# A change to a kernel

A Trainium2 kernel in raw Bass. Each change is traced through the code before it is run; then its result is given, and at the end why.

## The inputs

From the reference program:

~~~python
kernel_name = 'mk_sandwich_d2_jaxref_r8_e1bb50'
~~~

The reference program's inputs, by name, type and shape:

~~~text
L0_attn_data: float32 [2, 1024, 128]
L0_attn_W_qkv: float32 [128, 3072]
L0_attn_b_qkv: float32 [3072]
L0_attn_W_out: float32 [1024, 128]
L0_attn_b_out: float32 [128]
L0_ffn_enc_W: float32 [128, 256]
L0_ffn_enc_b: float32 [256]
L0_ffn_s2c_W: float32 [256, 64]
L0_ffn_s2c_b: float32 [64]
L0_ffn_rW1: float32 [64, 64]
L0_ffn_rb1: float32 [64]
L0_ffn_rW2: float32 [64, 8]
L0_ffn_rb2: float32 [8]
L0_ffn_We1: float32 [8, 64, 128]
L0_ffn_be1: float32 [8, 128]
L0_ffn_We2: float32 [8, 128, 64]
L0_ffn_be2: float32 [8, 64]
L0_ffn_c2s_W: float32 [64, 256]
L0_ffn_c2s_b: float32 [256]
L0_ffn_dec_W: float32 [256, 128]
L0_ffn_dec_b: float32 [128]
L0_ffn_ln_g: float32 [128]
L0_ffn_ln_b: float32 [128]
L1_attn_w_qkv: float32 [384, 128]
L1_attn_b_qkv: float32 [384]
L1_attn_w_o: float32 [128, 128]
L1_attn_b_o: float32 [128]
L1_ffn_Wr: float32 [128, 8]
L1_ffn_W1: float32 [8, 128, 512]
L1_ffn_b1: float32 [8, 512]
L1_ffn_W2: float32 [8, 512, 128]
L1_ffn_b2: float32 [8, 128]
~~~

## The kernel

This version passes the check below. Parts that the changes do not touch are left out, as marked.

~~~python
from contextlib import ExitStack
import concourse.bass as bass
from concourse import mybir
F32 = mybir.dt.float32
F32R = mybir.dt.float32r
BF16 = mybir.dt.bfloat16
ALU = mybir.AluOpType
ACT = mybir.ActivationFunctionType
X = mybir.AxisListType.X
P = 128
EPS = 1e-5
BANK = 512
TILES = BANK // P
# ... lines 14 to 24 left out
def wait(eng, sem, value):
    if not (isinstance(value, int) and value <= 0):
        eng.wait_ge(sem, value)
class Chain:
    def __init__(self, eng, sem, before=0):
        self.eng, self.sem, self.before, self.n = eng, sem, before, 0
    def link(self, ins):
        ins.then_inc(self.sem, 1)
        self.n += 1
        self.eng.wait_ge(self.sem, self.before + self.n)
def embed(nc, m, s):
    with ExitStack() as ctx:
        stats = ctx.enter_context(nc.sbuf_tensor("em_stats", [P, TILES, 6], F32))
        mv = ctx.enter_context(nc.sbuf_tensor("em_mv", [P, 4, TILES, 2], F32))
        rstd = ctx.enter_context(nc.sbuf_tensor("em_rstd", [P, 4, TILES], F32))
        xn = ctx.enter_context(nc.sbuf_tensor("em_xn", [P, 4, TILES, P], F32))
        turned = [ctx.enter_context(nc.psum_tensor(f"em_turned{c}", [P, BANK], F32)) for c in range(4)]
# ... lines 42 to 102 left out
def attention(nc, m, s):
    with ExitStack() as ctx:
        def sb(name, shape, dt=F32):
            return ctx.enter_context(nc.sbuf_tensor(name, shape, dt))
# ... lines 107 to 226 left out
        def _(pe):
# ... lines 228 to 232 left out
            def project_qk(u, what, c, p, n):
# ... lines 234 to 239 left out
                nc.tensor.matmul(out[:, :], w_lo[:, j, :], m.xT_hi[:, cols], start=False, stop=True
                                 ).then_inc(s["shared_full"][u.bank(what, c)], 1)
            def project_v(u, j, n):
                out = take(u, "v", j)
                for t in range(TILES):
                    tok = n * 1024 + (j * TILES + t) * P
                    last = nc.tensor.matmul(out[:, t * P:(t + 1) * P], m.xT[:, tok:tok + P], w_v[:, :],
                                            start=True, stop=True)
                last.then_inc(s["shared_full"][u.bank("v", j)], 1)
            def find_maxima(u, slot, place, p, n):
# ... lines 250 to 258 left out
                nc.tensor.matmul(out[:, :], q_both[n][h][:, qt * P:(qt + 1) * P], k_hi[n][h][:, C[kc]],
                                 start=True, stop=True).then_inc(s["shared_full"][u.bank("max", i)], 1)
            def shift_row(u, h, c, p, n):
# ... lines 262 to 268 left out
                last.then_inc(s["shared_full"][u.bank(f"row{h}", c)], 1)
            def score(p, n, kt, h, prepared, between):
# ... lines 271 to 273 left out
                wait(pe, s["exp_done"][h], (p * 2 + n) * 8 + kt)
                for part, (w, q, start) in enumerate(((k_hi, q_both, True), (k_lo, q_shift, False))):
# ... lines 276 to 278 left out
                    if part == 1:
                        last.then_inc(s["scores_ready"][h], 1)
                    between(h * 2 + part)
            def weigh(p, n, kt, between):
                for h in range(2):
                    pe.wait_ge(s["exp_done"][h], (p * 2 + n) * 8 + kt + 1)
                if kt == 0:
                    wait(pe, s["raw_out_ready"], p * 2 + n)
                for c in range(2):
                    for h in range(2):
                        last = nc.tensor.matmul(pv[HALF[h], C[c]], v[n][:, kt, HALF[h]],
                                                probs[h][:, kt % RING, C[c]], start=kt == 0, stop=kt == 7)
                    if c == 1:
                        last.then_inc(s["weighed"], 1)
                    between(4 + 2 * c)
                    between(5 + 2 * c)
            def sum_rows(u, p, n):
                for h in range(2):
                    pe.wait_ge(s["keys_added"][h], (p * 2 + n + 1) * 7)
                for c in range(2):
# ... lines 299 to 302 left out
                    last.then_inc(s["shared_full"][u.bank("sum", c)], 1)
            def project_out(u, p, n):
                pe.wait_ge(s["w_out_loaded"], p * 16 + 16)
                pe.wait_ge(s["normalised"], p * 2 + n + 1)
                for c in range(2):
                    out = take(u, "proj", c)
                    nc.tensor.matmul(out[:, :], w_out[:, :], heads_out[:, C[c]], start=True, stop=True
                                     ).then_inc(s["shared_full"][u.bank("proj", c)], 1)
# ... lines 311 to 363 left out
        def _(act):
            def got(u, *name):
                act.wait_ge(s["shared_full"][u.bank(*name)], u.earlier(*name) + 1)
# ... lines 367 to 375 left out
            def shift_rows(u, h, n):
                r = SHIFT_ROW[h]
                for c in range(2):
                    ps = got(u, f"row{h}", c)
                    nc.scalar.copy(q_shift[n][h][r:r + 1, C[c]], ps[r:r + 1, :]
                                   ).then_inc(s["shared_free"][u.bank(f"row{h}", c)], 1)
            def fetch_sums(u, p, n):
                wait(act, s["sum_cols_ready"], (p * 2 + n) * 32)
                for c in range(2):
                    ps = got(u, "sum", c)
                    nc.scalar.copy(row_sum[:, C[c]], ps[:, :]).then_inc(s["shared_free"][u.bank("sum", c)], 1)
            def exponentials(p, n, kt, first):
                st = p * 2 + n
                for h in range(2):
                    act.wait_ge(s["scores_ready"][h], st * 8 + kt + 1)
                    if kt >= RING or not first:
                        act.wait_ge(s["weighed"], st * 8 + kt - RING + 1)
                        act.wait_ge(s["keys_added"][h], st * 7 + (max(kt - RING, 1) if kt >= RING else kt + RING - 7))
                    nc.scalar.activation(probs[h][:, kt % RING, :], scores[h][:, :], ACT.Exp,
                                         scale=HD ** -0.5).then_inc(s["exp_done"][h], 1)
            def fetch_out(p, n):
                st = p * 2 + n
                act.wait_ge(s["weighed"], st * 8 + 8)
                wait(act, s["normalised"], st)
# ... lines 400 to 432 left out
        def _(dve):
            def got(u, *name):
                dve.wait_ge(s["shared_full"][u.bank(*name)], u.earlier(*name) + 1)
                return shared[u.bank(*name)]
            def done(u, *name):
                dve.wait_ge(s["shared_free"][u.bank(*name)], u.earlier(*name) + 1)
            def remainders(u, what, p, n):
                j = "qk".index(what)
                for c in range(2):
# ... lines 442 to 448 left out
                    last.then_inc(s["shared_free"][u.bank(what, c)], 1)
            def values(u, n):
                bias = b_v[:, :].unsqueeze(1).broadcast_to([P, TILES, P])
                for j in range(2):
                    ps = got(u, "v", j)
                    nc.vector.tensor_tensor(v[n][:, j * TILES:(j + 1) * TILES, :],
                                            ps[:, :].rearrange("p (t d) -> p t d", t=TILES), bias, ALU.add
                                            ).then_inc(s["shared_free"][u.bank("v", j)], 1)
            def find_maxima(u, slot):
                for i in MAXIMA[slot]:
                    h, qt, kc = i // 16, i % 16 // 2, i % 2
                    ps = got(u, "max", i)
                    nc.vector.tensor_reduce(maxima[:, h, qt, kc:kc + 1], ps[:, :], X, ALU.max
                                            ).then_inc(s["shared_free"][u.bank("max", i)], 1)
# ... lines 463 to 467 left out
            def invert(p, n):
                st = p * 2 + n
                dve.wait_ge(s["sum_cols_ready"], st * 32 + 32)
                wait(dve, s["inv_stored"], st * 16)
# ... lines 472 to 478 left out
            def add_projection(u, n):
                for c in range(2):
                    ps = got(u, "proj", c)
                    y = m.yT[:, n * 1024 + c * BANK:n * 1024 + (c + 1) * BANK]
                    nc.vector.tensor_tensor(y, ps[:, :], y, ALU.add).then_inc(s["shared_free"][u.bank("proj", c)], 1)
# ... lines 484 to 512 left out
            nc.vector.memset(m.yT[:, :], 0.0).then_inc(s["yT_clear"], 1)
# ... lines 514 to 531 left out
        def _(pool):
# ... lines 533 to 544 left out
            def step(p, n, first=False):
                st = p * 2 + n
                for kt in range(1, 8):
                    for h in range(2):
                        pool.wait_ge(s["exp_done"][h], st * 8 + kt + 1)
# ... lines 550 to 553 left out
                        else:
                            pool.wait_ge(s["keys_added"][h], st * 7 + kt - 1)
                            a = key_sum[n][h][:, :]
                        nc.gpsimd.tensor_tensor(key_sum[n][h][:, :], a, probs[h][:, kt % RING, :], ALU.add
                                                ).then_inc(s["keys_added"][h], 1)
# ... lines 559 to 563 left out
class Norms:
# ... lines 565 to 568 left out
    def norm(self, src, out):
        nc, dve = self.nc, self.chain.eng
        nc.vector.memset(self.carrier[:, :], 0.0)
        for t, tile in enumerate(src):
            last = nc.vector.bn_stats(self.stats[:, t, :], tile)
        self.chain.link(last)
        nc.vector.memset(self.carrier[:, :], 0.0)
        for t in range(len(src)):
            last = nc.vector.bn_aggr(self.mv[:, t, :], self.stats[:, t, :])
        last.then_inc(self.var_ready, 1)
        self.done = self.done + 1
        dve.wait_ge(self.root_ready, self.done)
        self.chain.link(nc.vector.reciprocal(self.rstd[:, :], self.rstd[:, :]))
        made = []
        for t, tile in enumerate(src):
            made.append(nc.vector.tensor_scalar(out[:, t, :], tile, self.mv[:, t, 0:1], self.rstd[:, t:t + 1],
                                                ALU.subtract, ALU.mult))
        return made[TILES - 1::TILES]
# ... lines 587 to 593 left out
def pick_two(nc, ch, t, logits, bias, rank, weights_wanted, weights_ready, value):
# ... lines 595 to 603 left out
    def choose(values, best, chosen):
        ch.link(nc.vector.tensor_reduce(best[:, :], values, X, ALU.max))
        ch.link(nc.vector.tensor_tensor(t.score[:, :, :], values, wide(best), ALU.is_equal))
        ch.link(nc.vector.tensor_tensor(t.score[:, :, :], t.score[:, :, :], ranks, ALU.mult))
        ch.link(nc.vector.tensor_reduce(t.first[:, :], t.score[:, :, :], X, ALU.max))
        ch.link(nc.vector.tensor_tensor(chosen[:, :, :], t.score[:, :, :], wide(t.first), ALU.is_equal))
    choose(t.logit[:, :, :], t.best1, t.chosen1)
    ch.link(nc.vector.scalar_tensor_tensor(out=t.rest[:, :, :], in0=t.chosen1[:, :, :], scalar=LEAST,
                                           in1=t.logit[:, :, :], op0=ALU.mult, op1=ALU.add))
# ... lines 613 to 615 left out
    ch.link(nc.vector.tensor_tensor(t.chosen1[:, :, :], t.chosen1[:, :, :], wide(t.weight1), ALU.mult))
    ch.link(nc.vector.tensor_tensor(t.chosen2[:, :, :], t.chosen2[:, :, :], wide(t.weight2), ALU.mult))
    return nc.vector.tensor_tensor(t.gates[:, :, :], t.chosen1[:, :, :], t.chosen2[:, :, :], ALU.add)
def weigh_two(nc, act, t, weights_wanted, weights_ready, value):
    act.wait_ge(weights_wanted, value)
    nc.scalar.activation(t.weight1[:, :], t.gap[:, :], ACT.Sigmoid)
    nc.scalar.activation(t.weight2[:, :], t.gap[:, :], ACT.Sigmoid, scale=-1.0).then_inc(weights_ready, 1)
def tiles_of(a):
    return [a[:, t, :] for t in range(a.shape[1])]
# ... lines 625 to 630 left out
        sb(f"{name}_{what}", [P, tiles]) for what in ("best1", "best2", "first", "gap", "weight1", "weight2"))
    return g
# ... lines 633 to 640 stand in the diff
    w.r1_raw, w.e1_raw = sb("r1_raw", [P, M0]), sb("e1_raw", [P, EXPERTS, P])
    w.r2, w.e2 = sb("r2", [M0, EXPERTS]), sb("e2", [P, EXPERTS, M0])
# ... lines 643 to 651 left out
def load_ffn0_weights(sp, m, s):
    w = m.ffn0
    def load(dst, src):
        sp.dma_start(dst, src).then_inc(s["f0_loaded"], 16)
# ... lines 656 to 678 left out
def ffn0(nc, m, s):
    with ExitStack() as ctx:
        def sb(name, shape, dt=F32):
            return ctx.enter_context(nc.sbuf_tensor(name, shape, dt))
# ... lines 683 to 687 left out
        post = sb("post", [P, 2 * TILES, P])
        xn = sb("xn", [P, 2 * TILES, P])
        xT_hi, xT_lo = m.xT_hi, m.xT_lo
# ... lines 691 to 697 stand in the diff
        g = [gating_buffers(sb, f"g0_{p}", 2 * TILES) for p in range(2)]
        mixed = [sb(f"mixed0_{p}", [P, PAIR]) for p in range(2)]
        gate_rows = [sb(f"gate_rows{p}", [P, EXPERTS // 2, PAIR]) for p in range(2)]
        gates_dram = nc.dram_tensor("gates", [2, EXPERTS, PAIR], F32, kind="Internal").ap()
        hidden = [[sb(f"hidden0_{c}{j}", [P, BANK]) for j in range(2)] for c in range(2)]
        part = [m.yT[:, c * BANK:(c + 1) * BANK] for c in range(2)]
        def pb(name):
            return ctx.enter_context(nc.psum_tensor(name, [P, BANK], F32))
        turned = [pb(f"turned0_{c}") for c in range(2)]
        narrow = [pb(f"narrow0_{c}") for c in range(2)]
        hid = [pb(f"hid0_{c}") for c in range(2)]
# ... lines 709 to 714 stand in the diff
        ROWS = [slice(0, TILES), slice(TILES, 2 * TILES)]
        HALF = [slice(0, M0), slice(M0, P)]
        block = ctx.enter_context(nc.Block())
        @block.sync
        def _(sp):
# ... lines 720 to 722 left out
            for p in range(2):
                sp.wait_ge(s["f0_gates_T"], p * 2 + 2)
                sp.dma_start(gates_dram[p], gates_T[:, :]).then_inc(s["f0_gates_stored"], 16)
# ... lines 726 to 732 stand in the diff
            nc.gpsimd.memset(r1_lo[M0:P, :].bitcast(F32), 0.0).then_inc(s["f0_split"], 1)
            pool.wait_ge(s["f0_split"], 1)
            pool.wait_ge(s["f0_w_hi"], 1)
            for n, (lo, raw, hi) in enumerate(((enc_lo[:, :], w.enc_raw[:, :], enc_hi[:, :]),
                                               (r1_lo[0:M0, :], w.r1_raw[0:M0, :], r1_hi[0:M0, :]),
                                               (e1_lo[0:M0, :, :], w.e1_raw[0:M0, :, :], e1_hi[0:M0, :, :]))):
                nc.gpsimd.tensor_tensor(lo, raw, hi.bitcast(F32), ALU.subtract).then_inc(s["f0_split"], 1)
                if n < 2:
# ... lines 741 to 762 stand in the diff
                            pe.wait_ge(s["f0_xT_hi"], p * 2 + 2)
                        pe.wait_ge(s["f0_split"], 4)
                        for j in range(2):
                            cols, out = slice(j * P, (j + 1) * P), WIDE_FRONT[c][j][:, :]
                            nc.tensor.matmul(out, enc_hi[:, cols], xT_hi[:, COLS[c]], start=True, stop=False)
# ... lines 768 to 787 stand in the diff
                            j = c * TILES + t
# ... lines 789 to 813 stand in the diff
                            tok = c * BANK + t * P
                            for j in range(2):
# ... lines 816 to 826 stand in the diff
                                         ).then_inc(s["f0_q"], 1)
                    for c in range(2):
                        if c == 1:
                            pe.wait_ge(s["f0_qT"], p * 2 + 2)
                        for t in range(TILES):
                            tok = c * BANK + t * P
                            last = nc.tensor.matmul(WIDE_BACK[c][t // 2][:, (t % 2) * 256:(t % 2) * 256 + 256],
                                                    xT2[:, tok:tok + P],
# ... lines 835 to 838 left out
            def expert_hidden(p, k):
                c = k % 2
                for j in range(2):
                    e = k // 2 * 2 + j
                    wait(pe, s["f0_hidden"], (p * STEPS0 + k - 1) * 2 + j + 1)
                    nc.tensor.matmul(hid[j][:, :], e1_hi[:, e, :], cont[p][:, COLS[c]], start=True, stop=False)
                    nc.tensor.matmul(hid[j][:, :], e1_lo[:, e, :], cont[p][:, COLS[c]], start=False, stop=True
                                     ).then_inc(s["f0_hidden_sum"], 1)
            def expert_out(p, k):
                c = k % 2
                pe.wait_ge(s["f0_hidden"], (p * STEPS0 + k) * 2 + 2)
                wait(pe, s["f0_part"], p * STEPS0 + k - 1)
                for j in range(2):
# ... lines 852 to 927 stand in the diff
                        nc.scalar.activation(m.qT[:, tok:tok + BANK], narrow[c][:, :], ACT.Identity,
                                             bias=w.q_b[:, 0:1]).then_inc(s["f0_qT"], 1)
            def relu(p, k):
                c = k % 2
                for j in range(2):
                    e = k // 2 * 2 + j
                    act.wait_ge(s["f0_hidden_sum"], (p * STEPS0 + k) * 2 + j + 1)
# ... lines 935 to 958 stand in the diff
            norms = Norms(nc, ch, m.carrier, s["f0_var"], s["f0_root"], m.eps, stats, mv, rstd, 0)
            def x_of(p):
# ... lines 961 to 1011 stand in the diff
                            tile = p * 2 * TILES + 4 * c + 2 * j
                            nc.vector.tensor_tensor(m.kv[:, tile:tile + 2, :],
                                                    WIDE_BACK[c][j][:, :].rearrange("p (t d) -> p t d", t=2),
                                                    w.kv_b[:, :].unsqueeze(1).broadcast_to([P, 2, 2 * P]), ALU.add
                                                    ).then_inc(s["f0_kv_read"], 1)
# ... lines 1017 to 1023 stand in the diff
                                               ).then_inc(s["f0_part"], 1)
                if pair:
                    dve.wait_ge(s["f0_part"], p * STEPS0 + k + 1)
                    ins = nc.vector.tensor_tensor(mixed[p][:, COLS[c]], mixed[p][:, COLS[c]], part[c][:, :], ALU.add)
                    if pair < EXPERTS // 2 - 1:
# ... lines 1029 to 1049 stand in the diff
def linear_attention(nc, m, s):
    with ExitStack() as ctx:
# ... lines 1052 to 1056 left out
        turned = ctx.enter_context(nc.psum_tensor("wo_turned", [P, P], F32))
# ... lines 1058 to 1064 left out
        def _(pe):
# ... lines 1066 to 1071 left out
            nc.tensor.transpose(turned[:, :], w_ordered[:, :], m.ident[:, :]).then_inc(s["wo_turned"], 1)
# ... lines 1073 to 1102 left out
FRONT_LINKS = NORMS1 * 2 + GATE_LINKS + 3
EXPERT_LINKS = EXPERTS
TAIL_LINKS = 3
def ffn1(nc, m, s):
    with ExitStack() as ctx:
        def sb(name, shape, dt=F32):
            return ctx.enter_context(nc.sbuf_tensor(name, shape, dt))
# ... lines 1110 to 1115 left out
        post = sb("post1", [P, TILES, P])
        xn = sb("xn1", [P, TILES, P])
# ... lines 1118 to 1126 left out
        def pb(name, shape):
            return ctx.enter_context(nc.psum_tensor(name, shape, F32))
# ... lines 1129 to 1131 left out
        eout = [pb(f"eout1_{b}", [P, BANK]) for b in range(2)]
        turned_t = turned[:, :].rearrange("p (t d) -> p t d", t=TILES)
# ... lines 1134 to 1148 left out
        def _(pool):
            for dst, src in ((bo[:, :], m.inputs["b_o1"].partition_broadcast(P)), (wr[:, :], m.inputs["Wr"]), (b2[:, :], m.inputs["b2"])):
                pool.dma_start(dst, src).then_inc(s["f1_small_loaded"], 16)
# ... lines 1152 to 1157 left out
        def _(pe):
# ... lines 1159 to 1165 left out
            def turn_x(i):
# ... lines 1167 to 1170 left out
            def route(i):
# ... lines 1172 to 1175 left out
            def turn_gates(i):
# ... lines 1177 to 1186 left out
            def expert_hidden(i, k):
                e, c = k // HC, k % HC
                if k >= 4 or not (isinstance(i, int) and i == 0):
                    pe.wait_ge(s["f1_hidden"], i * STEPS + (k - 3))
                cols = slice(c * P, (c + 1) * P)
                nc.tensor.matmul(hid[c][:, :], w1_hi[:, e, cols], chunk_cols(m.xT_hi, i), start=True, stop=False)
                nc.tensor.matmul(hid[c][:, :], w1_hi[:, e, cols], chunk_cols(m.xT_lo, i), start=False, stop=False)
                nc.tensor.matmul(hid[c][:, :], w1_lo[:, e, cols], chunk_cols(m.xT_hi, i), start=False, stop=True
                                 ).then_inc(s["f1_hidden_sum"], 1)
            def expert_out(i, k):
                e, c = k // HC, k % HC
                pe.wait_ge(s["f1_hidden"], i * STEPS + (k + 1))
                if c == 0 and (e >= 2 or not (isinstance(i, int) and i == 0)):
                    pe.wait_ge(s["f1_part"], i * EXPERTS + (e - 1))
                for t in range(TILES):
                    last = nc.tensor.matmul(eout_t[e % 2][:, t, :], hidden[c][:, t * P:(t + 1) * P],
                                            m.w2[:, e, c, :], start=c == 0 and t == 0, stop=c == HC - 1,
                                            skip_group_check=True)
                last.then_inc(s["f1_eout"], 1)
            def experts(i, last=False):
                for k in range(STEPS):
                    e, c = k // HC, k % HC
                    if isinstance(i, int) and i == 0 and c == 0:
                        pe.wait_ge(s["w1_split"], e + 1)
                    if not last:
                        if (e, c) == (2, 0):
                            pe.wait_ge(s["f1_biased"], i + 1)
                            attended(i + 1)
                        if (e, c) == (5, 0):
                            turn_x(i + 1)
                        if (e, c) == (6, 0):
                            route(i + 1)
                    expert_hidden(i, k)
                    if k == 0:
                        turn_gates(i)
                    if k == 2:
                        bias(i)
                    if k >= 2:
                        expert_out(i, k - 2)
                for k in (STEPS - 2, STEPS - 1):
                    expert_out(i, k)
# ... lines 1228 to 1236 left out
        def _(act):
# ... lines 1238 to 1250 left out
            def experts(i, first=False, last=False):
                norms = norms_of(NORMS1 if first else i * (NORMS1 + 1) + (NORMS1 - 1))
                for k in range(STEPS):
                    e, c = k // HC, k % HC
                    act.wait_ge(s["f1_hidden_sum"], i * STEPS + (k + 1))
                    if k >= HC or not first:
                        act.wait_ge(s["f1_eout"], i * STEPS + (k - HC + 1))
                    nc.scalar.activation(hidden[c][:, :], hid[c][:, :], ACT.Gelu, bias=b1[:, e, c:c + 1]
                                         ).then_inc(s["f1_hidden"], 1)
                    if k == 0:
                        take_gates(i)
                    if k == 1 and not first:
                        norms.root(act)
                    if last:
                        continue
                    if (e, c) == (1, 3):
                        take_q(i + 1)
                    if (e, c) in ((2, 3), (3, 3)):
                        norms.root(act)
                    if (e, c) == (5, 0):
                        take_x(i + 1)
                    if (e, c) == (6, 3):
                        weigh_two(nc, act, g, s["f1_gap"], s["f1_weights"], i + 2)
# ... lines 1274 to 1277 left out
            norms = norms_of(0)
# ... lines 1279 to 1289 left out
        def _(dve):
            def norms_of(ch, before):
                return Norms(nc, ch, m.carrier, s["f1_var"], s["f1_root"], m.eps, stats, mv, rstd, before)
            def x_of(i):
                return m.x[:, bass.ts(i, TILES), :]
# ... lines 1295 to 1302 left out
            def normalise(i, norms):
                norms.norm(x_tiles(i), xn)[-1].then_inc(s["f1_xn"], 1)
# ... lines 1305 to 1313 left out
            def tail(i, before):
                ch = Chain(dve, s["f1_tail"], i * TAIL_LINKS)
                norms = norms_of(ch, before)
                ch.link(norms.norm(tiles_of(mixed), final)[-1])
                nc.vector.tensor_tensor(x_of(i), x_of(i), final[:, :, :], ALU.add).then_inc(s["f1_x_out"], 1)
                assert ch.n == TAIL_LINKS, (ch.n, TAIL_LINKS)
            def experts(i, first=False, last=False):
# ... lines 1321 to 1327 left out
                front = None if last else Chain(dve, s["f1_front"], (i + 1) * FRONT_LINKS)
                norms = norms_of(front, norms_before)
                for e in range(EXPERTS):
                    gate = gates[:, :, e:e + 1].broadcast_to([P, TILES, P])
                    dve.wait_ge(s["f1_eout"], i * STEPS + (e + 1) * HC)
                    nc.vector.tensor_tensor(part[:, :, :], eout_t[e % 2], gate, ALU.mult).then_inc(s["f1_part"], 1)
# ... lines 1334 to 1353 left out
            front = Chain(dve, s["f1_front"])
            norms = norms_of(front, 0)
            add_attention(0, front, norms)
            normalise(0, norms)
            split_x(0)
            find_gates(0, front)
            experts(0, first=True)
            with dve.Fori(1, CHUNKS - 1) as i:
                experts(i)
            experts(CHUNKS - 1, last=True)
# ... lines 1364 to 1375 left out
f0_dec f0_dec_sum f0_decoded f0_dve f0_enc f0_enc2 f0_eout f0_gap f0_gates f0_gates_T f0_gates_stored
f0_gates_turned f0_hidden f0_hidden_sum f0_kv f0_kv_read f0_loaded f0_logits f0_mixed f0_part f0_q f0_qT
f0_root f0_router f0_spikes f0_spikes2 f0_split f0_tanh f0_var f0_w_hi f0_weights f0_x2_turned f0_xT2 f0_xT_hi
f0_xT_lo f0_x_turned f0_xn f0_xn2 f0_y_turned f1_attended f1_bias f1_biased f1_dve f1_eout f1_front f1_gap
f1_gates f1_gates_T f1_gates_turned f1_hidden f1_hidden_sum f1_loaded f1_logits f1_part f1_qT f1_root
f1_small_loaded f1_tail f1_var f1_weights f1_xT_hi f1_xT_lo f1_x_out f1_x_turned f1_xn filled ident0
ident_ready inv_stored inv_sum_ready inverted leading_copied leading_ready mix_ready mixed1 neg_max_ready
normalised pair_loaded qkv_T_ready qkv_turned rank_ready raw_out_ready same_head stored sum_cols_ready
# ... lines 1384 to 1390 stand in the diff
    m.out_tiles = out.rearrange("n (t p) d -> p (n t) d", p=P)
    with ExitStack() as ctx:
        def sb(name, shape, dt=F32):
            return ctx.enter_context(nc.sbuf_tensor(name, shape, dt))
        ctx.enter_context(nc.allow_non_contiguous_dma(reason="biases as columns"))
        s = {name: ctx.enter_context(nc.semaphore(name)) for name in SEMAPHORES}
        for name, count in SEMAPHORE_LISTS.items():
# ... lines 1398 to 1402 left out
        m.yT = sb("yT", [P, 2048])
        m.qT = m.xT
        m.ident, m.ident_bf = sb("ident", [P, P]), sb("ident_bf", [P, P], BF16)
# ... lines 1406 to 1431 left out
~~~

## The check

Each version is built for the chip and then run in the instruction-level simulator with its race detector on. The run must end, and the outputs must be finite and agree with the reference within bounds. A version can fail by a data race, a semaphore race, a deadlock, NaN or inf, wrong values, a read of memory that it has not written, or a refusal by the build. The simulator fills memory that was never written with NaN and refuses most reads of bytes that still belong to an earlier tile.

## Change 1, to the kernel above

~~~diff
--- before.py
+++ after.py
@@ -633,8 +633,17 @@
 M0, H0 = 64, 256
 PAIR = 2 * BANK
 STEPS0 = EXPERTS
-FRONT = {"norm_y": 0, "norm_x": 2, "turn_x": 4, "encode": 4, "condense": 5, "route": 6, "gate": 6, "turn_gates": 7}
-BACK = {"spread": 0, "decode": 1, "norm": 2, "affine": 3, "norm_again": 4, "norm_x": 6, "turn_x": 7, "attend": 7}
+FFN0_ORDER = [
+    ("norm_y", 0), ("norm_x", 0), ("turn_x", 0), ("norm_y", 1), ("encode", 0), ("condense", 0), ("norm_x", 1),
+    ("route", 0), ("gate", 0), ("turn_gates", 0),
+    ("turn_x", 1), ("encode", 1), ("experts", 0, 0), ("condense", 1), ("experts", 0, 1), ("experts", 0, 2),
+    ("route", 1), ("experts", 0, 3), ("gate", 1), ("experts", 0, 4), ("turn_gates", 1), ("experts", 0, 5),
+    ("experts", 0, 6), ("experts", 0, 7),
+    ("experts", 1, 0), ("spread", 0), ("experts", 1, 1), ("decode", 0), ("experts", 1, 2), ("experts", 1, 3),
+    ("norm", 0), ("experts", 1, 4), ("affine", 0), ("experts", 1, 5), ("experts", 1, 6), ("norm_again", 0),
+    ("experts", 1, 7),
+    ("spread", 1), ("decode", 1), ("norm_x_again", 0), ("turn_x_again", 0), ("norm", 1), ("attend", 0), ("affine", 1),
+    ("norm_again", 1), ("norm_x_again", 1), ("turn_x_again", 1), ("attend", 1)]
 def ffn0_weights(nc, m, sb):
     w = m.ffn0 = Buffers()
     w.enc_raw, w.s2c = sb("enc_raw", [P, H0]), sb("s2c", [P, 2, M0])
@@ -691,7 +700,8 @@
         spikes = sb("spikes", [P, 2, PAIR])
         router = sb("router", [M0, PAIR])
         gates_T = sb("gates_T", [EXPERTS, PAIR])
-        decoded = sb("decoded", [P, 2 * TILES, P])
+        decoded = [sb("decoded", [P, 2 * TILES, P]),
+                   m.yT[:, PAIR:2 * PAIR].rearrange("p (t d) -> p t d", t=2 * TILES)]
         xT2 = spikes[:, 0, :]
         stats, mv, rstd = sb("stats0", [P, 2 * TILES, 6]), sb("mv0", [P, 2 * TILES, 2]), sb("rstd0", [P, 2 * TILES])
         cont = [sb(f"cont{p}", [P, PAIR], F32R) for p in range(2)]
@@ -709,6 +719,7 @@
         eout = [pb(f"eout0_{c}") for c in range(2)]
         turned_t = [a[:, :].rearrange("p (t d) -> p t d", t=TILES) for a in turned]
         logits = turned[0][:, 0:2 * TILES * EXPERTS].rearrange("p (t e) -> p t e", t=2 * TILES)
+        TURNED_Y = [turned_t, [a[:, :].rearrange("p (t d) -> p t d", t=TILES) for a in eout]]
         WIDE_FRONT = [narrow, turned]
         WIDE_BACK = [turned, narrow]
         COLS = [slice(0, BANK), slice(BANK, PAIR)]
@@ -726,7 +737,7 @@
                 sp.wait_ge(s["f0_gates_stored"], p * 16 + 16)
                 for e in range(EXPERTS):
                     sp.dma_start(gate_rows[p][HALF[e % 2], e // 2, :], gates_dram[p, e].partition_broadcast(M0)
-                                 ).then_inc(s["f0_rows"][e // 2], 16)
+                                 ).then_inc(s["f0_rows"][p * 4 + e // 2], 16)
         @block.gpsimd
         def _(pool):
             nc.gpsimd.memset(e1_lo[M0:P, :, :].bitcast(F32), 0.0)
@@ -741,22 +752,21 @@
                     pool.wait_ge(s["f0_split"], n + 2)
         @block.tensor
         def _(pe):
-            def turn(c, src):
+            def turn(out, src):
                 for t in range(TILES):
-                    last = nc.tensor.transpose(turned_t[c][:, t, :], src(t), m.ident[:, :])
+                    last = nc.tensor.transpose(out[:, t, :], src(t), m.ident[:, :])
                 return last
-            def front(p, place):
-                if place == FRONT["norm_y"]:
-                    if p:
-                        pe.wait_ge(s["f0_gates_T"], p * 2)
+            def front(piece, p):
+                if piece == "norm_y":
                     for c in range(2):
                         tok = p * PAIR + c * BANK
-                        turn(c, lambda t: m.yT[:, tok + t * P:tok + (t + 1) * P]).then_inc(s["f0_y_turned"], 1)
-                if place == FRONT["turn_x"]:
+                        turn(TURNED_Y[p][c], lambda t: m.yT[:, tok + t * P:tok + (t + 1) * P]).then_inc(s["f0_y_turned"], 1)
+                if piece == "turn_x":
+                    wait(pe, s["f0_gates_T"], p * 2)
                     for c in range(2):
                         pe.wait_ge(s["f0_xn"], p * 2 + c + 1)
-                        turn(c, lambda t: xn[:, c * TILES + t, :]).then_inc(s["f0_x_turned"], 1)
-                if place == FRONT["encode"]:
+                        turn(turned_t[c], lambda t: xn[:, c * TILES + t, :]).then_inc(s["f0_x_turned"], 1)
+                if piece == "encode":
                     for c in range(2):
                         pe.wait_ge(s["f0_xT_lo"], p * 2 + c + 1)
                         if c == 1:
@@ -768,20 +778,20 @@
                             nc.tensor.matmul(out, enc_hi[:, cols], xT_lo[:, COLS[c]], start=False, stop=False)
                             nc.tensor.matmul(out, enc_lo[:, cols], xT_hi[:, COLS[c]], start=False, stop=True
                                              ).then_inc(s["f0_enc"], 1)
-                if place == FRONT["condense"]:
+                if piece == "condense":
                     for c in range(2):
                         for j in range(2):
                             pe.wait_ge(s["f0_spikes"], p * 4 + 2 * c + 2)
                             last = nc.tensor.matmul(narrow[c][0:M0, :], w.s2c[:, j, :], spikes[:, j, COLS[c]],
                                                     start=j == 0, stop=j == 1)
                         last.then_inc(s["f0_cont"], 1)
-                if place == FRONT["route"]:
+                if piece == "route":
                     for c in range(2):
                         pe.wait_ge(s["f0_cont_lo"], p * 2 + c + 1)
                         nc.tensor.matmul(narrow[c][0:M0, :], r1_hi[:, :], cont[p][:, COLS[c]], start=True, stop=False)
                         nc.tensor.matmul(narrow[c][0:M0, :], r1_lo[:, :], cont[p][:, COLS[c]], start=False, stop=True
                                          ).then_inc(s["f0_router"], 1)
-                if place == FRONT["gate"]:
+                if piece == "gate":
                     for c in range(2):
                         pe.wait_ge(s["f0_tanh"], p * 2 + c + 1)
                         for t in range(TILES):
@@ -789,25 +799,23 @@
                             last = nc.tensor.matmul(logits[:, j, :], router[:, j * P:(j + 1) * P], w.r2[:, :],
                                                     start=True, stop=True)
                     last.then_inc(s["f0_logits"], 1)
-                if place == FRONT["turn_gates"]:
+                if piece == "turn_gates":
                     pe.wait_ge(s["f0_gates"], p + 1)
                     for c in range(2):
                         for t in range(TILES):
                             last = nc.tensor.transpose(turned[c][0:EXPERTS, t * P:(t + 1) * P],
                                                        g[p].gates[:, c * TILES + t, :], m.ident[:, :])
                         last.then_inc(s["f0_gates_turned"], 1)
-            def back(p, place):
-                if place == BACK["spread"]:
+            def back(piece, p):
+                if piece == "spread":
                     pe.wait_ge(s["f0_gates_T"], 4)
-                    if p:
-                        pe.wait_ge(s["f0_kv_read"], p * 4)
-                        pe.wait_ge(s["f0_qT"], p * 2)
+                    wait(pe, s["f0_dec_sum"], p * 2)
                     for c in range(2):
                         pe.wait_ge(s["f0_mixed"], p * 2 + c + 1)
                         for j in range(2):
                             nc.tensor.matmul(WIDE_BACK[c][j][:, :], w.c2s[:, j * P:(j + 1) * P], mixed[p][:, COLS[c]],
                                              start=True, stop=True).then_inc(s["f0_enc2"], 1)
-                if place == BACK["decode"]:
+                if piece == "decode":
                     for c in range(2):
                         pe.wait_ge(s["f0_spikes2"], p * 4 + 2 * c + 2)
                         for t in range(TILES):
@@ -816,11 +824,13 @@
                                 last = nc.tensor.matmul(turned_t[c][:, t, :], spikes[:, j, tok:tok + P],
                                                         w.dec[:, j, :], start=j == 0, stop=j == 1)
                         last.then_inc(s["f0_dec"], 1)
-                if place == BACK["turn_x"]:
+                if piece == "turn_x_again":
+                    pe.wait_ge(s["f0_dec_sum"], 4)
+                    wait(pe, s["f0_kv_read"], p * 4)
                     for c in range(2):
                         pe.wait_ge(s["f0_xn2"], p * 2 + c + 1)
-                        turn(c, lambda t: xn[:, c * TILES + t, :]).then_inc(s["f0_x2_turned"], 1)
-                if place == BACK["attend"]:
+                        turn(turned_t[c], lambda t: xn[:, c * TILES + t, :]).then_inc(s["f0_x2_turned"], 1)
+                if piece == "attend":
                     for c in range(2):
                         pe.wait_ge(s["f0_xT2"], p * 2 + c + 1)
                         nc.tensor.matmul(narrow[c][:, :], qkv_T[:, 0, :], xT2[:, COLS[c]], start=True, stop=True
@@ -852,76 +862,74 @@
                     last = nc.tensor.matmul(eout[c][HALF[j], :], w.e2[:, k // 2 * 2 + j, :], hidden[c][j][:, :],
                                             start=True, stop=True)
                 last.then_inc(s["f0_eout"], 1)
-            def experts(p, beside, other):
-                expert_hidden(p, 0)
-                for k in range(STEPS0):
-                    if k + 1 < STEPS0:
-                        expert_hidden(p, k + 1)
-                    expert_out(p, k)
-                    beside(other, k)
+            def experts(p, k):
+                if k == 0:
+                    expert_hidden(p, 0)
+                if k + 1 < STEPS0:
+                    expert_hidden(p, k + 1)
+                expert_out(p, k)
             pe.wait_ge(s["f0_loaded"], 16 * FFN0_LOADS)
             for c in range(3):
                 last = nc.tensor.transpose(hid[0][:, c * P:(c + 1) * P], w.qkv_raw[:, c, :], m.ident[:, :])
             last.then_inc(s["qkv_turned"], 1)
-            for k in range(STEPS0):
-                front(0, k)
             pe.wait_ge(s["qkv_T_ready"], 1)
-            experts(0, front, 1)
-            experts(1, back, 0)
-            for k in range(STEPS0):
-                back(1, k)
+            for piece, p, *k in FFN0_ORDER:
+                if piece == "experts":
+                    experts(p, *k)
+                front(piece, p)
+                back(piece, p)
         @block.scalar
         def _(act):
             norms = Norms(nc, None, m.carrier, s["f0_var"], s["f0_root"], m.eps, stats, mv, rstd, 0)
-            def front(p, place):
-                if place == FRONT["norm_y"] or place == FRONT["norm_x"]:
+            def front(piece, p):
+                if piece in ("norm_y", "norm_x"):
                     norms.root(act)
-                if place == FRONT["turn_x"]:
+                if piece == "turn_x":
                     for c in range(2):
                         act.wait_ge(s["f0_x_turned"], p * 2 + c + 1)
                         nc.scalar.copy(xT_hi[:, COLS[c]], turned[c][:, :]).then_inc(s["f0_xT_hi"], 1)
-                if place == FRONT["encode"]:
+                if piece == "encode":
                     for c in range(2):
                         for j in range(2):
                             act.wait_ge(s["f0_enc"], p * 4 + 2 * c + j + 1)
                             nc.scalar.activation(spikes[:, j, COLS[c]], WIDE_FRONT[c][j][:, :], ACT.Sigmoid,
                                                  bias=w.enc_b[:, j:j + 1]).then_inc(s["f0_spikes"], 1)
-                if place == FRONT["condense"]:
+                if piece == "condense":
                     for c in range(2):
                         act.wait_ge(s["f0_cont"], p * 2 + c + 1)
                         nc.scalar.activation(cont[p][0:M0, COLS[c]], narrow[c][0:M0, :], ACT.Identity,
                                              bias=w.s2c_b[:, 0:1]).then_inc(s["f0_cont_hi"], 1)
-                if place == FRONT["route"]:
+                if piece == "route":
                     for c in range(2):
                         act.wait_ge(s["f0_router"], p * 2 + c + 1)
                         nc.scalar.activation(router[:, COLS[c]], narrow[c][0:M0, :], ACT.Tanh, bias=w.r1_b[:, 0:1]
                                              ).then_inc(s["f0_tanh"], 1)
-                if place == FRONT["gate"]:
+                if piece == "gate":
                     weigh_two(nc, act, g[p], s["f0_gap"], s["f0_weights"], p + 1)
-                if place == FRONT["turn_gates"]:
+                if piece == "turn_gates":
                     wait(act, s["f0_gates_stored"], p * 16)
                     for c in range(2):
                         act.wait_ge(s["f0_gates_turned"], p * 2 + c + 1)
                         nc.scalar.copy(gates_T[:, COLS[c]], turned[c][0:EXPERTS, :]).then_inc(s["f0_gates_T"], 1)
-            def back(p, place):
-                if place == BACK["spread"]:
+            def back(piece, p):
+                if piece == "spread":
                     for c in range(2):
                         for j in range(2):
                             act.wait_ge(s["f0_enc2"], p * 4 + 2 * c + j + 1)
                             nc.scalar.activation(spikes[:, j, COLS[c]], WIDE_BACK[c][j][:, :], ACT.Sigmoid,
                                                  bias=w.c2s_b[:, j:j + 1]).then_inc(s["f0_spikes2"], 1)
-                if place == BACK["decode"]:
+                if piece == "decode":
                     for c in range(2):
                         act.wait_ge(s["f0_dec_sum"], p * 2 + c + 1)
-                        nc.scalar.activation(decoded[:, ROWS[c], :], decoded[:, ROWS[c], :], ACT.Sigmoid
+                        nc.scalar.activation(decoded[p][:, ROWS[c], :], decoded[p][:, ROWS[c], :], ACT.Sigmoid
                                              ).then_inc(s["f0_decoded"], 1)
-                if place in (BACK["norm"], BACK["norm_again"], BACK["norm_x"]):
+                if piece in ("norm", "norm_again", "norm_x_again"):
                     norms.root(act)
-                if place == BACK["turn_x"]:
+                if piece == "turn_x_again":
                     for c in range(2):
                         act.wait_ge(s["f0_x2_turned"], p * 2 + c + 1)
                         nc.scalar.copy(xT2[:, COLS[c]], turned[c][:, :]).then_inc(s["f0_xT2"], 1)
-                if place == BACK["attend"]:
+                if piece == "attend":
                     for c in range(2):
                         act.wait_ge(s["f0_q"], p * 2 + c + 1)
                         tok = p * PAIR + c * BANK
@@ -935,24 +943,22 @@
                     wait(act, s["f0_eout"], p * STEPS0 + k - 1)
                     nc.scalar.activation(hidden[c][j][:, :], hid[j][:, :], ACT.Relu, bias=w.e1_b[:, e:e + 1]
                                          ).then_inc(s["f0_hidden"], 1)
-            def experts(p, beside, other):
-                relu(p, 0)
-                for k in range(STEPS0):
-                    if k + 1 < STEPS0:
-                        relu(p, k + 1)
-                    beside(other, k)
+            def experts(p, k):
+                if k == 0:
+                    relu(p, 0)
+                if k + 1 < STEPS0:
+                    relu(p, k + 1)
             act.wait_ge(s["qkv_turned"], 1)
             nc.scalar.copy(qkv_T[:, :, :], hid[0][:, 0:3 * P].rearrange("p (c d) -> p c d", c=3)
                            ).then_inc(s["qkv_T_ready"], 1)
             nc.scalar.copy(enc_hi[:, :], w.enc_raw[:, :])
             nc.scalar.copy(r1_hi[:, :], w.r1_raw[:, :])
             nc.scalar.copy(e1_hi[:, :, :], w.e1_raw[:, :, :]).then_inc(s["f0_w_hi"], 1)
-            for k in range(STEPS0):
-                front(0, k)
-            experts(0, front, 1)
-            experts(1, back, 0)
-            for k in range(STEPS0):
-                back(1, k)
+            for piece, p, *k in FFN0_ORDER:
+                if piece == "experts":
+                    experts(p, *k)
+                front(piece, p)
+                back(piece, p)
         @block.vector
         def _(dve):
             ch = Chain(dve, s["f0_dve"])
@@ -961,51 +967,51 @@
                 return m.x[:, p * 2 * TILES:(p + 1) * 2 * TILES, :]
             def over_rows(row):
                 return row[:, :].unsqueeze(1).broadcast_to([P, 2 * TILES, P])
-            def front(p, place):
-                if place == FRONT["norm_y"]:
+            def front(piece, p):
+                if piece == "norm_y":
                     dve.wait_ge(s["f0_y_turned"], p * 2 + 2)
-                    ch.link(norms.norm([tile for c in range(2) for tile in tiles_of(turned_t[c])], post)[-1])
-                if place == FRONT["norm_x"]:
+                    ch.link(norms.norm([tile for c in range(2) for tile in tiles_of(TURNED_Y[p][c])], post)[-1])
+                if piece == "norm_x":
                     ch.link(nc.vector.tensor_tensor(x_of(p), x_of(p), post[:, :, :], ALU.add))
                     for last in norms.norm(tiles_of(x_of(p)), xn):
                         last.then_inc(s["f0_xn"], 1)
-                if place == FRONT["turn_x"]:
+                if piece == "turn_x":
                     for c in range(2):
                         dve.wait_ge(s["f0_xT_hi"], p * 2 + c + 1)
                         nc.vector.tensor_tensor(xT_lo[:, COLS[c]], turned[c][:, :], xT_hi[:, COLS[c]].bitcast(F32),
                                                 ALU.subtract).then_inc(s["f0_xT_lo"], 1)
-                if place == FRONT["condense"]:
+                if piece == "condense":
                     for c in range(2):
                         dve.wait_ge(s["f0_cont_hi"], p * 2 + c + 1)
                         nc.vector.scalar_tensor_tensor(out=cont[p][M0:P, COLS[c]], in0=narrow[c][0:M0, :],
                                                        scalar=w.s2c_b[:, 0:1],
                                                        in1=cont[p][0:M0, COLS[c]].bitcast(F32),
                                                        op0=ALU.add, op1=ALU.subtract).then_inc(s["f0_cont_lo"], 1)
-                if place == FRONT["gate"]:
+                if piece == "gate":
                     dve.wait_ge(s["f0_logits"], p + 1)
                     pick_two(nc, ch, g[p], logits, w.r2_b, m.rank, s["f0_gap"], s["f0_weights"], p + 1
                              ).then_inc(s["f0_gates"], 1)
                     dve.wait_ge(s["f0_gates"], p + 1)
-            def back(p, place):
-                if place == BACK["decode"]:
+            def back(piece, p):
+                if piece == "decode":
                     for c in range(2):
                         dve.wait_ge(s["f0_dec"], p * 2 + c + 1)
-                        nc.vector.tensor_tensor(decoded[:, ROWS[c], :], turned_t[c],
+                        nc.vector.tensor_tensor(decoded[p][:, ROWS[c], :], turned_t[c],
                                                 w.dec_b[:, :].unsqueeze(1).broadcast_to([P, TILES, P]), ALU.add
                                                 ).then_inc(s["f0_dec_sum"], 1)
-                if place == BACK["norm"]:
+                if piece == "norm":
                     dve.wait_ge(s["f0_decoded"], p * 2 + 2)
-                    ch.link(norms.norm(tiles_of(decoded), post)[-1])
-                if place == BACK["affine"]:
+                    ch.link(norms.norm(tiles_of(decoded[p]), post)[-1])
+                if piece == "affine":
                     ch.link(nc.vector.tensor_tensor(post[:, :, :], post[:, :, :], over_rows(w.ln_g), ALU.mult))
                     ch.link(nc.vector.tensor_tensor(post[:, :, :], post[:, :, :], over_rows(w.ln_b), ALU.add))
-                if place == BACK["norm_again"]:
-                    ch.link(norms.norm(tiles_of(post), decoded)[-1])
-                if place == BACK["norm_x"]:
-                    ch.link(nc.vector.tensor_tensor(x_of(p), x_of(p), decoded[:, :, :], ALU.add))
+                if piece == "norm_again":
+                    ch.link(norms.norm(tiles_of(post), decoded[p])[-1])
+                if piece == "norm_x_again":
+                    ch.link(nc.vector.tensor_tensor(x_of(p), x_of(p), decoded[p][:, :, :], ALU.add))
                     for last in norms.norm(tiles_of(x_of(p)), xn):
                         last.then_inc(s["f0_xn2"], 1)
-                if place == BACK["attend"]:
+                if piece == "attend":
                     for c in range(2):
                         for j in range(2):
                             dve.wait_ge(s["f0_kv"], p * 4 + 2 * c + j + 1)
@@ -1017,7 +1023,7 @@
             def weigh(p, k):
                 c, pair = k % 2, k // 2
                 dve.wait_ge(s["f0_eout"], p * STEPS0 + k + 1)
-                dve.wait_ge(s["f0_rows"][pair], p * 32 + 32)
+                dve.wait_ge(s["f0_rows"][p * 4 + pair], 32)
                 to = part[c][:, :] if pair else mixed[p][:, COLS[c]]
                 nc.vector.scalar_tensor_tensor(out=to, in0=eout[c][:, :], scalar=w.e2_b[:, pair:pair + 1],
                                                in1=gate_rows[p][:, pair, COLS[c]], op0=ALU.add, op1=ALU.mult
@@ -1029,21 +1035,16 @@
                         ch.link(ins)
                     else:
                         ins.then_inc(s["f0_mixed"], 1)
-            def experts(p, beside, other):
-                for k in range(STEPS0):
-                    weigh(p, k)
-                    beside(other, k)
             for e in range(EXPERTS):
                 last = nc.vector.memset(m.rank[:, e:e + 1], float(EXPERTS - e))
             last.then_inc(s["rank_ready"], 1)
             dve.wait_ge(s["rank_ready"], 1)
             dve.wait_ge(s["f0_loaded"], 16 * FFN0_LOADS)
-            for k in range(STEPS0):
-                front(0, k)
-            experts(0, front, 1)
-            experts(1, back, 0)
-            for k in range(STEPS0):
-                back(1, k)
+            for piece, p, *k in FFN0_ORDER:
+                if piece == "experts":
+                    weigh(p, *k)
+                front(piece, p)
+                back(piece, p)
 D1 = P
 DH1 = 16
 HEADS1 = 8
@@ -1384,7 +1385,7 @@
 vk_masked vk_summed w1_hi_ready w1_loaded w1_split w_hi_ready w_out_loaded w_split weighed wo_loaded
 wo_ordered wo_ready wo_turned yT_clear
 """.split()
-SEMAPHORE_LISTS = {'x_loaded': 4, 'shared_free': 2, 'shared_full': 2, 'exp_done': 2, 'scores_ready': 2, 'keys_added': 2, 'f0_rows': 4}
+SEMAPHORE_LISTS = {'x_loaded': 4, 'shared_free': 2, 'shared_full': 2, 'exp_done': 2, 'scores_ready': 2, 'keys_added': 2, 'f0_rows': 8}
 def build(nc, inputs, out):
     m = Buffers()
     m.inputs = inputs
~~~

### Trace

1. Hunks in order.
 - `FRONT`/`BACK` become the list `FFN0_ORDER`.
 - `decoded` becomes a pair; `decoded[1]` is a view of `m.yT[:, 1024:2048]`.
 - `TURNED_Y` puts p=1's turned y in the two `eout` banks.
 - `f0_rows` is indexed `p * 4 + e // 2` by SP.
 - PE: pieces by name; waits changed in `norm_y`, `turn_x`, `spread`, `turn_x_again`; `experts(p, k)` does one step; the `qkv_T_ready` wait moves ahead of all pieces.
 - ACT and DVE: the same renaming; `decoded[p]`, `TURNED_Y[p][c]`; `weigh` waits `f0_rows[p * 4 + pair] >= 32`.
 - `SEMAPHORE_LISTS`: `f0_rows` goes 4 to 8.

2. Is the list complete? Each of the eight front and eight back pieces occurs once for p=0 and once for p=1. Experts 0,0..7 and 1,0..7 each occur once, ascending. No front name equals a back name, and `piece in (...)` tests a tuple, so `front("experts", p)` does nothing. The norms run on ACT and DVE as y0, x0, y1, x1, norm0, again0, x_again0, norm1, again1, x_again1, so root counts pair up. `Chain.n` follows DVE program order.

3. Can PE's `norm_y` 1 collide in `eout`? It issues without a wait, and `eout` has no earlier user in this function. DVE waits `f0_y_turned >= 4`, both banks finished. The next writer is `expert_out(0,0)`, whose `f0_part` wait is for -1 and skipped. PE must first pass `encode` 1, waiting `f0_xT_lo >= 3, 4`. DVE makes those in `turn_x` 1, behind the linked end of `norm_y` 1. Ordered.

4. Bank `turned`, front half. `norm_y` 0 is read by DVE before `f0_xn`, which `turn_x` 0 waits on. `encode` c=1 writes both `turned` banks after `f0_xT_hi >= 2` and `f0_xT_lo >= 2`. `condense` 0 waits `f0_spikes` up to 4, so ACT has left before `gate` 0 writes `logits` there. `turn_gates` 0 waits `f0_gates >= 1`. `turn_x` 1 now has `wait(pe, s["f0_gates_T"], p * 2)`, that is 2, both ACT copies. The moved wait sits where the bank is reused.

5. Bank `narrow`, front half. `encode` 1 c=0 overwrites what `route` 0 left for Tanh; PE's `gate` 0 waited `f0_tanh >= 1, 2` earlier. `condense` 1 waits `f0_spikes >= 6, 8`, and `route` 1 waits `f0_cont_lo >= 3, 4`, which itself follows `f0_cont_hi`. Both readers are covered.

6. Back half: `spread` 1 lost its waits on `f0_kv_read` and `f0_qT`. Was either needed? No `attend` precedes `spread` 1 in the list. Its `turned` banks hold `decode` 0, covered by `f0_dec_sum >= 2`; its `narrow` banks were left by ACT at `f0_spikes2 >= 4`, which `decode` 0 awaited. `spread` 0 follows `f0_gates_T >= 4` and `gate` 1's Tanh waits. `decode` 1 waits `f0_spikes2 >= 6, 8`. `turn_x_again` 0 waits `f0_dec_sum >= 4`. `attend` 0 writes `narrow` after those spikes2 waits. `turn_x_again` 1 waits `f0_kv_read >= 4`, all four c,j reads of p=0, freeing `turned` and `narrow`. The `f0_qT` condition for p=0 is met inside `attend` 0 before kv c=1.

7. `spikes` and its alias `xT2`: ACT writes in the order encode0, encode1, spread0, spread1, xT2 of 0, xT2 of 1. Each write waits on a PE increment issued after the previous PE reader. The PSUM page of the Trainium skill states that matmuls start and complete in program order, so that increment implies the readers ended. For instance `f0_x2_turned >= 3` follows `attend` 0, the last reader of `xT2` for p=0. The same argument covers PE's reads of `xT_hi` and `router`.

8. `decoded[1]` over y. Its first write is DVE `decode` 1. PE's reads of columns 1024..2047 ended before DVE passed `f0_y_turned >= 4`. `part` uses columns 0..1023, so there is no overlap. The view has 8 tiles of 128, matching `ROWS`. `decode` 1 comes while `decoded[0]` still awaits `norm_x_again` 0; separate buffers keep it intact. Whether left-out code uses the upper half of `m.yT` meanwhile is not printed.

9. Shared DVE buffers. `post`: `norm_x` 0 links its add before `norm_y` 1 rewrites it, and `norm_again` 0 links before `norm` 1. `xn`: `norm_x` 1 follows DVE's wait `f0_xT_hi >= 2`, so PE has read p=0. `norm_x_again` 0 follows `f0_xT_hi >= 4`. `norm_x_again` 1 follows DVE's `attend` 0, whose `f0_kv` increments come after PE's `turn_x_again` 0.

 `norm` 1 comes after `norm_x_again` 0, whose last scalings only increment `f0_xn2`. Could `mv` or `rstd` change under them? Before `bn_aggr`, `self.chain.link(last)` waits for a later `bn_stats` on the same engine; the PSUM page calls the Vector queue strict FIFO. ACT rewrites `rstd` only after `f0_var`. Closed.

10. `f0_rows`: p=1 gates are now stored during experts 0,4 onward, while p=0 weighing goes on. Can increments mix? Index `p * 4 + e // 2` spans 0..7; each semaphore gets two DMAs, 32 in all, and the wait is for the full 32. The DMA page's warning about in-flight transfers sharing a count does not bite, because only the full sum is awaited. `gates_T` rewriting for p=1 is behind `f0_gates_stored >= 16`. Four more semaphores fit unless the list nears the limit; the list is partly left out.

11. Deadlock? PE, ACT and DVE walk one list, so a dependency between them must point to the same or an earlier piece. Experts 0,0: PE hidden 0, ACT relu 0, PE hidden 1 (`f0_hidden >= 1, 2`), out 0, relu 1. Middle, 0,3: hidden 4 needs `f0_hidden >= 7, 8` from relu 3, done in ACT's 0,2; out 3 needs `f0_part >= 2`, from weigh 1; relu 4 needs `f0_eout >= 3`. Boundary 1,0: hidden needs 15, 16 from relu 7 in 0,6; out needs `f0_part >= 7`; relu(1,0) needs `f0_eout >= 7`, relu(1,1) needs 8. Last, 1,7: out needs `f0_part >= 14`. Weigh 0,0 needs rows from SP, which needs `f0_gates_T >= 2`, earlier. `attend` 0: ACT passes `norm` 1's root first; DVE's `norm` 1 needs only `f0_decoded >= 4`. The early `qkv_T_ready` wait depends on ACT's first copy alone. No cycle.

12. Values: `f0_mixed` reaches 2 at weigh 0,7, before `spread` 0; `f0_mixed >= 3, 4` serve `spread` 1. Weigh still accumulates per pair as printed.

13. No fault was found. The riskiest new access is p=1's transposed y in `eout`, closed by `encode` 1's wait on `f0_xT_lo`; next is `decoded[1]` over y, closed by `f0_y_turned >= 4`. Remaining doubt lies in unprinted uses of `m.yT` and the semaphore total. The forecast is a pass.

Verdict before the run: it passes the check (chance of passing: 91 in 100).

### Result

The version passed the check.

## Why change 1 passed

A near version failed with a semaphore race:

~~~text
SemaphoreRace: SP (I-3960) increments semaphore 228:f0_rows2 from 32 to 48 and is not ordered after DVE (I-4831)'s wait for it >= 32, which can be met by SP (I-3949) (incremented it to 16), SP (I-3950) (incremented it to 32) and also by SP (I-3950) (incremented it to 32) and this update: on hardware the wait may pass after either.
~~~

From that version to this one:

~~~diff
--- before.py
+++ after.py
@@ -738,5 +738,5 @@
                 for e in range(EXPERTS):
                     sp.dma_start(gate_rows[p][HALF[e % 2], e // 2, :], gates_dram[p, e].partition_broadcast(M0)
-                                 ).then_inc(s["f0_rows"][e // 2], 16)
+                                 ).then_inc(s["f0_rows"][p * 4 + e // 2], 16)
         @block.gpsimd
         def _(pool):
@@ -1024,5 +1024,5 @@
                 c, pair = k % 2, k // 2
                 dve.wait_ge(s["f0_eout"], p * STEPS0 + k + 1)
-                dve.wait_ge(s["f0_rows"][pair], p * 32 + 32)
+                dve.wait_ge(s["f0_rows"][p * 4 + pair], 32)
                 to = part[c][:, :] if pair else mixed[p][:, COLS[c]]
                 nc.vector.scalar_tensor_tensor(out=to, in0=eout[c][:, :], scalar=w.e2_b[:, pair:pair + 1],
@@ -1386,5 +1386,5 @@
 wo_ordered wo_ready wo_turned yT_clear
 """.split()
-SEMAPHORE_LISTS = {'x_loaded': 4, 'shared_free': 2, 'shared_full': 2, 'exp_done': 2, 'scores_ready': 2, 'keys_added': 2, 'f0_rows': 4}
+SEMAPHORE_LISTS = {'x_loaded': 4, 'shared_free': 2, 'shared_full': 2, 'exp_done': 2, 'scores_ready': 2, 'keys_added': 2, 'f0_rows': 8}
 def build(nc, inputs, out):
     m = Buffers()
~~~

The riskiest place is the gate rows. `FFN0_ORDER` puts `("gate", 1)` after `("experts", 0, 3)` and `("turn_gates", 1)` after `("experts", 0, 4)`. So SP may issue the p=1 row DMAs before DVE's `weigh(0, 4)` to `weigh(0, 7)` have waited for the p=0 rows of pairs 2 and 3.

In the near version both passes increment `s["f0_rows"][e // 2]`. The message shows SP taking `f0_rows2` from 32 to 48 with nothing ordering it after DVE's wait for 32 or after the increments that the wait counts. That is the p=0 wait of pair 2, which stands in `weigh(0, 4)` and `weigh(0, 5)`; the message gives only instruction ids, so it does not say which of the two. Pair 3 was equally exposed; not run.

In the kernel before the change, DVE reached `gate` of p=1 only after `weigh(0, 6)` had passed the wait on pair 3, the last pair. The chain `f0_gates`, `f0_gates_T`, `f0_gates_stored` then held the p=1 row DMAs back.

Here `s["f0_rows"][p * 4 + e // 2]`, the wait `s["f0_rows"][p * 4 + pair], 32` and the count 8 give each semaphore two DMAs, 32 in all. No p=1 increment can meet a p=0 wait. The message gives the rule; the DMA page backs it with one semaphore per in-flight slot. The pass settles nothing about the chip.

The trace in hindsight. The forecast was right. Step 10 decided it: it asked whether p=1 row DMAs can mix with p=0 weighing, and closed it with "Index `p * 4 + e // 2` spans 0..7" and two DMAs of 16 per semaphore, which recounts to 32. The near version's failure is that very mixing. Steps 8 and 10 left doubts on unprinted lines, the other uses of `m.yT` and the semaphore total; the result settles both for the build and the simulator.

To carry over. When pieces are reordered so that a second pass's DMAs may start before the first pass's waits are over, check whether both passes count on one semaphore. If they do, find the chain that holds the later increments behind every earlier wait, or behind the increments that the wait counts.
